# A change to a kernel

A Trainium2 kernel in raw Bass. Each change is traced through the code before it is run; then its result is given, and at the end why.

## The inputs

The reference program's inputs, by name, type and shape:

~~~text
L0_attn_x_bld: float32 [2, 1024, 128]
L0_attn_Wq: float32 [128, 16, 64]
L0_attn_Wkv_down: float32 [128, 32]
L0_attn_Wk_up: float32 [32, 16, 64]
L0_attn_Wv_up: float32 [32, 16, 64]
L0_attn_Wout: float32 [16, 64, 128]
L0_ffn_base_W: float32 [128, 128]
L0_ffn_base_b: float32 [128]
L0_ffn_shared_A: float32 [16, 128]
L0_ffn_shared_B: float32 [128, 16]
L0_ffn_routed_A: float32 [6, 16, 128]
L0_ffn_routed_B: float32 [6, 128, 16]
L0_ffn_router_W: float32 [6, 128]
L0_ffn_router_b: float32 [6]
L0_c: float32 [2, 128]
L0_wmod: float32 [128, 768]
L1_attn_in_proj_w: float32 [384, 128]
L1_attn_in_proj_b: float32 [384]
L1_attn_out_w: float32 [128, 128]
L1_attn_out_b: float32 [128]
L1_ffn_norm_w: float32 [128]
L1_ffn_w_macro: float32 [4, 128]
L1_ffn_w_micro: float32 [4, 2, 128]
L1_ffn_w1: float32 [8, 256, 128]
L1_ffn_w2: float32 [8, 128, 256]
L1_c: float32 [2, 128]
L1_wmod: float32 [128, 768]
~~~

## The kernel

This version passes the check below. Parts that the changes do not touch are left out, as marked.

~~~python
from contextlib import ExitStack
import numpy as np
import concourse.bass as bass
from concourse import mybir
F32 = mybir.dt.float32
F16 = mybir.dt.float16
BF16 = mybir.dt.bfloat16
ALU = mybir.AluOpType
ACT = mybir.ActivationFunctionType
AX = mybir.AxisListType
P = 128
B, L, D = 2, 1024, 128
T = B * L
NT = T // P
CH = 512
NC = T // CH
H0, C0, HD0 = 16, 32, 64
GR = 4
NG = B * H0 // GR
QB = L // P
NH, HD1, WIN, SHIFT = 8, 16, 64, 32
NGR, E1, F1 = 4, 8, 256
UP = 64.0
WARM = 16
NEG = -1e30
LN_EPS = 1e-5
SEGS = [(0, kb, kb * P) for kb in range(4)] + [(1, kb, max(0, kb - 4) * P) for kb in range(QB)]
SUB = len(SEGS)
DIAG = [k for k, (c, kb, q0) in enumerate(SEGS) if kb >= 4 * c]
PAIRS = SUB // 2
LAG, SUM_LAG = 2, 5
VALUES_FIRST = (1, 5)
BURSTS = [[(4, 0)], [(5, 0)], [(6, 0)], [(0, 0), (2, 0)], [(3, 0)], [(7, 0)], [(1, 0), (5, 1)], [(7, 1)],
          [(4, 1), (6, 1)]]
NB = len(BURSTS)
assert sorted(u for b in BURSTS for u in b) == [(i, h) for i in range(QB) for h in range(1 + (i >= 4))]
PRE, EXTRA = NB + 1, ((3, 1),)
SLOTS = ((8, 1), (10, 1), (0, 1), (1, 1), (2, 1), (4, 1), (5, 1), (6, 1), (7, 1))
STEPS = SUB * NG
TURN = 8
TAIL = NG - 2
def columns(m):
    at = 0
    for i, half in BURSTS[m % NB]:
        width = min(CH, (i + 1) * P - half * CH)
        yield i, half, at, width
        at += width
def burst_table():
    table, m = {}, PRE
    for t in range(STEPS):
        for part in range(2):
            if ((t % SUB, part) in SLOTS or (t, part) in EXTRA) and m < NB * NG:
                table[t, part] = m
                m += 1
    assert m == NB * NG
    return table
BURST_AT = burst_table()
def turn_of(t):
    return t // SUB + 1 if t % SUB == TURN and t // SUB + 1 < NG else None
def project_of(t):
    n = t // SUB - 2
    return n if t % SUB == TURN and 0 <= n < TAIL else None
def projected(g, c):
    return g // 2 * 2 + c
Q_LOTS = [(0, 1), (1, 2), (2, GR), (GR, NG)]
FFN_NORMS = [(n, c) for ns, h in (((3, 4), 0), ((3, 4), 1), ((5,), 0), ((5,), 1)) for n in ns
             for c in (2 * h, 2 * h + 1)]
UNITS = 2 * NC * E1
HALF = 2 * E1
AHEAD = 3
HB, HH = 4, 3
OUT_AT = [UNITS - 14, UNITS - 12, UNITS - 6]
ROUTE_AT = [5, 6, 8, 9, 10]
LAST_STAGE = 5
LATER_Q = [(n // 2, n % 2) for n in range(2, 2 * NG)]
def fills_of(k):
    return list(range(sum(SHARE[:k]), sum(SHARE[:k + 1])))
def later_q_of(k):
    return LATER_Q[2 * k:2 * k + 2] if k >= 0 else []
def program(nc, a, out):
    with ExitStack() as ctx:
        def sb(name, shape, dt=F32):
            return ctx.enter_context(nc.sbuf_tensor(name, shape, dt))
        def sem(name):
            return ctx.enter_context(nc.semaphore(name))
        bank = [ctx.enter_context(nc.psum_tensor(f"bank{i}", [P, CH], F32)) for i in range(2)]
        stT = ctx.enter_context(nc.psum_tensor("stT", [P, 2, 2 * CH], F32))
        bankY = ctx.enter_context(nc.psum_tensor("bankY", [P, CH], F32))
        bankM = ctx.enter_context(nc.psum_tensor("bankM", [P, CH], F32))
# ... lines 90 to 109 left out
        NR = R0 * (E0 + 1)
# ... lines 111 to 116 left out
        earlier = sb("earlier", [P, E0, E0])
# ... lines 118 to 130 left out
        def sa(name, shape, dt=F32):
            return attn.enter_context(nc.sbuf_tensor(name, shape, dt))
# ... lines 133 to 190 left out
        S = {n: sem(n) for n in (
# ... lines 192 to 199 left out
        N = {n: sem("n_" + n) for n in ("mean", "centred", "squared", "var", "ln", "rstd", "scaled", "h")}
        W = {n: sem("w_" + n) for n in (
# ... lines 202 to 208 left out
        E = {n: sem("e_" + n) for n in (
# ... lines 210 to 215 left out
        cw_dram = nc.dram_tensor("cw_rows", (2 * NC, E1, CH), F32).ap()
        block = ctx.enter_context(nc.Block())
        def norm_count(k, name, v):
            if k >= 3 and name in ("squared", "var", "ln", "rstd"):
                return NC * 3 + FFN_NORMS.index((k, v - 1)) + 1
            return NC * (k - (name == "mean")) + (2 if name == "h" and k == 3 else 0) + v
        def next_half(u):
            g = u // HALF + 1
            return (g // 2, g % 2, u % HALF) if 0 <= u and g < 4 else (0, 0, -1)
        def need(eng, s, v):
            if not isinstance(v, int) or v > 0:
                eng.wait_ge(s, v)
        def windows(eng, body):
            def slot(j):
                body(j, lambda d: (j - d, (j - d) % 2) if 0 <= j - d < NT else None)
            for j in range(6):
                slot(j)
            with eng.Fori(3, NT // 2) as n:
                for p in range(2):
                    body(2 * n + p, lambda d: (2 * n + p - d, (p + d) % 2))
            for j in range(NT, NT + LAST_STAGE):
                slot(j)
        def shifted_pieces(c):
            b, at = c // 2, (c % 2) * CH
            if at == 0:
                return [((b + 1) * L - SHIFT, b * L, SHIFT), (b * L, b * L + SHIFT, CH - SHIFT)]
            return [(b * L + at - SHIFT, b * L + at, CH)]
        def need_low(eng, u):
            if u >= 0:
                eng.wait_ge(E["hid_lo_odd" if u % 2 else "hid_lo_even"], u // 2 + 1)
        def q_bank(n):
            return quad[2 + n] if n < 2 else bank[n % 2][:]
        centred = [bank[0][:], bank[1][:], bankY[:], quad[0]]
        def probs_of(t):
            return (probs_b[t // 2 % 2] if t % 2 else probs_a[t // 2 % 3])
        def summed(eng, pp):
            eng.wait_ge(S["sums_ready"], 2 * pp + 2)
        def y_slot_free(eng, g, c):
            if g >= 3:
                eng.wait_ge(S["proj_done"], projected(g - 3, c) + 1)
        def sum_pieces(pp, hs):
            a, b = probs_of(2 * pp)[:, hs], probs_of(2 * pp + 1)[:, hs]
            qa, qb = SEGS[2 * pp % SUB][2], SEGS[(2 * pp + 1) % SUB][2]
            return a[:, :, qb - qa:CH - qa], b[:, :, 0:CH - qb]
        h2_count = sum(len(shifted_pieces(c)) for c in range(NC))
# ... lines 261 to 284 left out
            def place_queries(lot):
                g0, g1 = Q_LOTS[lot]
                sp.wait_ge(S["q_hi_ready"], 2 * g1)
                sp.wait_ge(*((S["q_lo_later"], 2 * g1 - 2) if lot else (S["q_lo_ready"], 2)))
                bq, g2, g3 = g0 // GR, g0 % GR, g0 % GR + g1 - g0
                for j in range(GR):
                    for row, src in ((0, q_hi), (C0, q_lo), (2 * C0, q_hi)):
                        sp.dma_start(q_st[row:row + C0, GR * g0 + j:GR * g1:GR, :],
                                     src[bq][C0 * j:C0 * j + C0, g2:g3, :]).then_inc(q_placed[lot], 16)
# ... lines 294 to 319 left out
        def _(pool):
# ... lines 321 to 363 left out
            def later_low(g, c):
                n, cs = 2 * g + c, slice(c * CH, (c + 1) * CH)
                pool.wait_ge(S["q_staged"], n - 1)
                pool.tensor_tensor(q_lo[g // GR][:, g % GR, cs], q_stage[n % 2], q_hi[g // GR][:, g % GR, cs],
                                   ALU.subtract).then_inc(S["q_lo_later"], 1)
            def normalise(g):
                pool.wait_ge(S["inv_ready"], 2 * g + 2)
                pool.wait_ge(S["y_moved"], 2 * g + 2)
                y_slot_free(pool, g, 1)
                pool.tensor_tensor(y_n[:, g % 3, 1, :], y_raw[:, 1, :], ln_sum[:, 1, :], ALU.mult)\
                    .then_inc(S["y_n1_ready"], 1)
            def mask(t):
                for hs in (slice(0, 2), slice(2, 4)):
                    pool.wait_ge(S["exp_done"], 4 * t + hs.stop)
                    pool.sem_inc(S["pool_passed"], 1)
                    tri = probs_of(t)[:, hs, 0:P]
                    pool.affine_select(out=tri, in_=tri, compare_op=ALU.is_ge, fill=0.0, base=0,
                                       pattern=[[0, 2], [1, P]], channel_multiplier=-1)\
                        .then_inc(S["masked"], 1)
            def add_pair(pp, hs):
                g, p = pp // PAIRS, pp % PAIRS
                pool.wait_ge(S["lat_done"], 2 * pp + 1)
                if 2 * p + 1 in DIAG:
                    pool.wait_ge(S["masked"], 16 * g + 2 * DIAG.index(2 * p + 1) + 2)
                else:
                    pool.wait_ge(S["exp_done"], 8 * pp + 8)
                a, b = sum_pieces(pp, hs)
                pool.tensor_tensor(a, a, b, ALU.add).then_inc(S["sums_ready"], 1)
            for g, c in LATER_Q:
                later_low(g, c)
            for t in range(STEPS + 2):
                if t % SUB == 6 and t > SUB:
                    normalise(t // SUB - 1)
                if 1 <= t <= STEPS and (t - 1) % SUB in DIAG:
                    mask(t - 1)
                pp = (t - 2) // 2
                if 0 <= pp < STEPS // 2:
                    add_pair(pp, slice(2 - 2 * (t % 2), 4 - 2 * (t % 2)))
            normalise(NG - 1)
            pool.wait_ge(S["x_updated"], NG)
            pool.memset(wx[:, :, 0:R0], 1.0).then_inc(W["consts_b"], 1)
            pool.wait_ge(N["h"], norm_count(2, "h", h2_count))
            pool.wait_ge(W["k_biased"], NC)
            def window(j, stage):
                if stage(2):
                    i, q = stage(2)
                    need(pool, W["v_product"], i - 1)
                    pool.sem_inc(S["pool_passed"], 1)
                    pool.tensor_copy(hwin[:, q, :], hT[:, bass.ds(i * P, P)]).then_inc(W["hwin_ready"], 1)
                if stage(0):
                    i, q = stage(0)
                    need(pool, W["s_product"], i - 1)
                    pool.sem_inc(S["pool_passed"], 1)
                    shape = [P, NH, WIN]
                    for w in range(2):
                        pool.tensor_tensor(kx[:, q, w],
                                           kT[:, bass.ds(i * P + w * WIN, WIN)].unsqueeze(1).broadcast_to(shape),
                                           head_of[:].unsqueeze(2).broadcast_to(shape), ALU.mult)\
                            .then_inc(W["k_ready"], 1)
            windows(pool, window)
            for u in range(1, UNITS, 2):
                pool.wait_ge(E["hid_hi"], u + 1)
                pool.tensor_tensor(hidh[:, u % HH, 1, :], hid[:, u % HB, :], hidh[:, u % HH, 0, :], ALU.subtract)\
                    .then_inc(E["hid_lo_odd"], 1)
        @block.tensor
        def _(pe):
            mm = pe.matmul
            pe.wait_ge(S["ident_step"], 2)
            for i in range(WARM):
                mm(bank[1][:, 0:P], identf[:], identf[:], start=True, stop=True)
            def turn_in(c):
                pe.wait_ge(x_loaded[c], 16)
                if c >= 2:
                    pe.wait_ge(S["xT_ready"], c - 1)
                for i in range(4):
                    m = pe.transpose(quad[c % 2][:, i * P:(i + 1) * P], x_rows[:, 4 * c + i, :], identf[:])
                m.then_inc(S["x_turned"], 1)
            def centre_in(c):
                pe.wait_ge(S["xT_ready"], c + 1)
                mm(centred[c], centre_w[:], xT[:, c * CH:(c + 1) * CH], start=True, stop=True).then_inc(N["centred"], 1)
            def var_in(c):
                pe.wait_ge(N["squared"], c + 1)
                if c >= 2:
                    pe.wait_ge(N["ln"], c - 1)
                mm(quad[2 + c % 2], mean_w[:], sq[:, c * CH:(c + 1) * CH], start=True, stop=True).then_inc(N["var"], 1)
            def modulations(lo, hi):
                for n in range(lo, hi):
                    m = mm(bankM[:, n * B:(n + 1) * B], wmod[:, n // 6, n % 6 * D:(n % 6 + 1) * D],
                           csil[:, 2, n // 6 * B:n // 6 * B + B], start=True, stop=True)
                return m
            turn_in(0)
            turn_in(1)
            pe.wait_ge(S["centre_w"], 2)
            centre_in(0)
            centre_in(1)
            turn_in(2)
            turn_in(3)
            pe.wait_ge(S["shift_loaded"], 16)
            pe.wait_ge(S["silu_ready"], 1)
            modulations(0, 2).then_inc(S["shift_product"], 1)
            pe.wait_ge(S["ident_step"], 5)
            var_in(0)
            var_in(1)
            centre_in(2)
            centre_in(3)
            pe.wait_ge(S["qk_loaded"], 16 * 6)
            for h in range(H0):
                m = mm(quad[1][:, h * C0:(h + 1) * C0], wqT[:, h, :], wkT[:, h, :], start=True, stop=True)
            m.then_inc(S["qk_product"], 1)
            var_in(2)
            var_in(3)
            def norm(k, x_ready, centre):
                def mean(c):
                    x_ready(pe, c)
                    if c >= 2:
                        pe.wait_ge(N["centred"], norm_count(k, "centred", c - 1))
                    mm(quad[c % 2], mean_w[:], xT[:, c * CH:(c + 1) * CH], start=True, stop=True)\
                        .then_inc(N["mean"], 1)
                def var(c):
                    pe.wait_ge(N["squared"], norm_count(k, "squared", c + 1))
                    if c >= 2:
                        pe.wait_ge(N["ln"], norm_count(k, "ln", c - 1))
                    mm(quad[2 + c % 2], mean_w[:], sq[:, c * CH:(c + 1) * CH], start=True, stop=True)\
                        .then_inc(N["var"], 1)
                for i in range(NC + 1):
                    if i < NC and centre:
                        mean(i)
                    if i >= 1:
                        var(i - 1)
            pe.wait_ge(S["qk_ready"], 1)
            def latents(c):
                pe.wait_ge(N["h"], norm_count(0, "h", c + 1))
                if c >= 2:
                    pe.wait_ge(S["lat_ready"], c - 1)
                    pe.wait_ge(S["lat_top"], c - 1)
                mm(bank[c % 2][:], wkv[:].rearrange("p r c -> p (r c)"), hT[:, c * CH:(c + 1) * CH],
                   start=True, stop=True).then_inc(S["lat_product"], 1)
            def queries(g, c):
                n = 2 * g + c
                b = g // GR
                if n < 2:
                    pe.wait_ge(N["h"], norm_count(0, "h", c + 1))
                if n == 2:
                    pe.wait_ge(S["lat_ready"], NC)
                    pe.wait_ge(S["lat_top"], NC)
                if n >= 4:
                    pe.wait_ge(S["q_staged"], n - 3)
                mm(q_bank(n), qk[:, (g % GR) * P:(g % GR + 1) * P],
                   hT[:, b * L + c * CH:b * L + (c + 1) * CH], start=True, stop=True).then_inc(S["q_product"], 1)
            pe.wait_ge(N["ln"], norm_count(0, "ln", NC))
            queries(0, 0)
            queries(0, 1)
            latents(0)
            latents(1)
            def latent_rows(part):
                if part == 0:
                    pe.wait_ge(N["h"], norm_count(0, "h", NC))
                for i in range(4 * part, 4 * part + 4):
                    m = mm(bankY[:, i * C0:(i + 1) * C0], hT[:, i * P:(i + 1) * P], wkv[:, 0, :], start=True, stop=True)
                if part == 3:
                    m.then_inc(S["latO_product"], 1)
            def value_weights():
                pe.wait_ge(S["w_attn_loaded"], 32)
                pe.wait_ge(S["ln_done"], 1)
                for g in range(H0 // GR):
                    for j in range(GR):
                        h = GR * g + j
                        m = mm(bankM[C0 * j:C0 * j + C0, g * D:(g + 1) * D], wvT[:, h, :], wo[:, h, :],
                               start=True, stop=True)
                m.then_inc(S["vo_product"], 1)
            def gate_products():
                pe.wait_ge(S["gate_loaded"], 32)
                pe.wait_ge(S["ln_done"], 3)
                for lo, hi in ((2, 7), (7, 12)):
                    m = modulations(lo, hi)
                    for i in range(2):
                        mm(bankM[:, P:CH], q_hi[0][:, 0, 0:P], q_hi[0][:, 0, P:CH], start=True, stop=True)
                m.then_inc(S["mod_product"], 1)
            def keep_clock(n):
                for i in range(n):
                    mm(bank[1][:], q_hi[0][:, 0, 0:P], q_hi[0][:, 0, 0:CH], start=True, stop=True)
            def burst(m):
                g = m // NB
                bq = g // GR
                if m % NB == 0:
                    pe.wait_ge(S["q_hi_ready"], 2 * g + 2)
                if m == 0:
                    pe.wait_ge(S["lat_hi"], NC // B)
                    pe.wait_ge(S["q_lo_ready"], 2)
                    pe.wait_ge(N["h"], norm_count(0, "h", NC))
                    pe.wait_ge(S["consts"], 7)
                else:
                    pe.wait_ge(S["max_taken"], m)
                parts = list(columns(m))
                diag = [at + width for i, half, at, width in parts if i // 4 == half]
                for i, half, at, width in parts:
                    k0 = bq * L + half * CH
                    for j in range(GR):
                        r = slice(C0 * j, C0 * j + C0)
                        last = mm(quad[j][:, at:at + width], q_hi[bq][r, g % GR, i * P:(i + 1) * P],
                                  lat_hi[r, k0:k0 + width], start=(at == 0), stop=(at + width == CH and not diag))
                for end in diag:
                    for j in range(GR):
                        last = mm(quad[j][:, end - P:end], identb[:], maskb[:], start=False, stop=(end == diag[-1]))
                last.then_inc(S["scores_ready"], 1)
            def turn_max(g):
                pe.wait_ge(S["row_max_ready"], g + 1)
                pe.transpose(quad[2][0:GR * QB, 0:P], row_max[:], identf[:]).then_inc(S["max_turned"], 1)
            def project(n):
                first, c = n // 2 * 2, n % 2
                to = bankM[:] if n < TAIL else quad[c]
                if n < TAIL:
                    pe.wait_ge(S["ln_done"], 2 * (n + 2) + 1)
                pe.wait_ge(S[("y_n0_ready", "y_n1_ready")[c]], first + 2)
                for g in (first, first + 1):
                    m = mm(to, vo[:, g % GR, :], y_n[:, g % 3, c, :], start=(g == first), stop=(g > first))
                m.then_inc(S["proj_done"], 1)
            def scores_t(t, part):
                g, k = t // SUB, t % SUB
                bq = g // GR
                c, kb, q0 = SEGS[k]
                if k == 0 and part == 0:
                    lot = next(i for i, (g0, g1) in enumerate(Q_LOTS) if g0 <= g < g1)
                    pe.wait_ge(q_placed[lot], 16 * 3 * GR)
                    pe.wait_ge(S["max_placed"], 16 * (g + 1))
                for j in (2 * part, 2 * part + 1):
                    e = 4 * t + j
                    if e >= 2:
                        pe.wait_ge(S["exp_done"], e - 1)
                    mm(bank[e % 2][:, 0:CH - q0], lat[0:97, bq * L + kb * P:bq * L + (kb + 1) * P],
                       q_st[0:97, GR * g + j, c * CH + q0:(c + 1) * CH], start=True, stop=True)\
                        .then_inc(S["st_ready"], 1)
            def values(t):
                g, k = t // SUB, t % SUB
                c, kb, q0 = SEGS[k]
                v = 2 * g + c
                if k in DIAG:
                    pe.wait_ge(S["masked"], 16 * g + 2 * DIAG.index(k) + 2)
                else:
                    pe.wait_ge(S["exp_done"], 4 * t + 4)
                if kb == 0 and v > 0:
                    pe.wait_ge(S["y_moved"], v)
                for j in range(GR):
                    m = mm(bankY[C0 * j:C0 * j + C0, q0:CH], latO[:, g // GR * QB + kb, :],
                           probs_of(t)[:, j, 0:CH - q0], start=(kb == 0), stop=(kb == 4 * c + 3))
                m.then_inc(S["lat_done"], 1)
            def sums(pp):
                g = pp // PAIRS
                c, kb, q0 = SEGS[2 * pp % SUB]
                v = 2 * g + c
                summed(pe, pp)
                if kb == 0 and v > 0:
                    pe.wait_ge(S["ln_done"], v)
                if kb == 0 and c == 1 and g < 2:
                    pe.wait_ge(S[("vo_ready", "gates_moved")[g]], 1)
                if kb == 0 and c == 1 and 0 <= g - 2 < TAIL:
                    pe.wait_ge(S["x_updated"], g - 1)
                for j in range(GR):
                    m = mm(bankM[C0 * j:C0 * j + C0, q0:CH], ones32[:], probs_of(2 * pp)[:, j, 0:CH - q0],
                           start=(kb == 0), stop=(kb == 4 * c + 2))
                m.then_inc(S["ones_done"], 1)
            for m in range(PRE):
                burst(m)
                if m == 0:
                    latents(2)
                    latents(3)
                for q in later_q_of(m - 1):
                    queries(*q)
                if 3 <= m < 7:
                    latent_rows(m - 3)
                if m == NB - 1:
                    pe.wait_ge(S["q_staged"], 2 * NG - 2)
                    keep_clock(10)
                    turn_max(0)
                    keep_clock(3)
                    pe.wait_ge(S["neg_max_ready"], 1)
            keep_clock(8)
            pe.wait_ge(S["lat_ready"], NC)
            pe.wait_ge(S["latO_ready"], 1)
            for t in range(STEPS + SUM_LAG):
                turned, drawn = turn_of(t), project_of(t)
                pp = (t - SUM_LAG) // 2 if t % 2 and t >= SUM_LAG else None
                first = t % SUB in VALUES_FIRST
                if first and 0 <= t - LAG < STEPS:
                    values(t - LAG)
                if t < STEPS:
                    scores_t(t, 0)
                if first and pp is not None:
                    sums(pp)
                if not first and 0 <= t - LAG < STEPS:
                    values(t - LAG)
                if (t, 0) in BURST_AT:
                    burst(BURST_AT[t, 0])
                if t < STEPS:
                    scores_t(t, 1)
                if not first and pp is not None:
                    sums(pp)
                if drawn is not None:
                    project(drawn)
                if t == TURN:
                    value_weights()
                if t == SUB + TURN:
                    gate_products()
                if turned is not None:
                    turn_max(turned)
                    pe.wait_ge(S["neg_max_ready"], turned + 1)
                if (t, 1) in BURST_AT:
                    burst(BURST_AT[t, 1])
            project(NG - 2)
            project(NG - 1)
            pe.wait_ge(S["x_updated"], NG)
            norm(1, lambda e, c: None, True)
            pe.wait_ge(W["small_loaded"], 16 * 12)
            for i in range(NT):
                if i % 4 == 0:
                    pe.wait_ge(N["h"], norm_count(1, "h", i // 4 + 1))
                m = mm(bank[0][:, i * E0:(i + 1) * E0], hT[:, i * P:(i + 1) * P], rw[:], start=True, stop=True)
            m.then_inc(W["logits"], 1)
            lowb, outb = (bank[1], bankY), (bankM, bank[0])
            def low(c):
                if c >= 2:
                    pe.wait_ge(W["low_ready"], c - 1)
                mm(lowb[c % 2][0:NR, :], downT[:], hT[:, c * CH:(c + 1) * CH], start=True, stop=True)\
                    .then_inc(W["low_product"], 1)
            low(0)
            low(1)
            pe.wait_ge(W["weights_ready"], 1)
            for c in range(NC):
                for i in range(4):
                    m = pe.transpose(quad[c][0:NR, i * P:(i + 1) * P], wx[:, 4 * c + i, :], identf[:])
                m.then_inc(W["wx_turned"], 1)
            for c in range(NC):
                if c >= 2:
# ... lines 697 to 711 left out
            def out_product(c):
                pe.wait_ge(W["o_ready"], 4 * (c + 1))
                if c >= 2:
                    pe.wait_ge(W["att_ready"], c - 1)
                mm(bank[c % 2][:], owT[:], oT[:, c * CH:(c + 1) * CH], start=True, stop=True)\
                    .then_inc(W["att_product"], 1)
# ... lines 718 to 770 left out
            def mean(c):
                pe.wait_ge(W["x_att"], (3, 3, 6, 6)[c])
                if c >= 2:
                    pe.wait_ge(N["centred"], norm_count(3, "centred", c - 1))
                mm(quad[c % 2], mean_w[:], xT[:, c * CH:(c + 1) * CH], start=True, stop=True).then_inc(N["mean"], 1)
            def var(k, c):
                pe.wait_ge(N["squared"], norm_count(k, "squared", c + 1))
                if k < 5:
                    pe.wait_ge(N["ln"], norm_count(k, "ln", c + 1) - 2)
                    to = quad[2 + c % 2]
                elif c % 2 == 0:
                    pe.wait_ge(E["cw_moved"], NC + c)
                    to = bankM[:]
                else:
                    pe.wait_ge(E["z"], c + 1)
                    to = bank[1][:]
                mm(to, mean_w[:], sq[:, c * CH:(c + 1) * CH], start=True, stop=True).then_inc(N["var"], 1)
            def logits(k, h):
                pe.wait_ge(E["xn"], NC * k + 2 * h + 2)
                need(pe, E["cw_moved"], NC * k + 2 * h)
                for i in range(NT // 2):
                    at = (NT // 2 * h + i) * P
                    m = mm(bankM[:, i * 12:(i + 1) * 12], xc[:, at:at + P], wrT[:], start=True, stop=True)
                m.then_inc(E["logits"], 1)
            def turn_weights(k, c):
                pe.wait_ge(E["weights_ready"], 2 * k + c // 2 + 1)
                if c % 2:
                    pe.wait_ge(E["cw_moved"], NC * k + c)
                for i in range(4):
                    m = pe.transpose(bankM[0:E1, i * P:(i + 1) * P], wts[:, 4 * (c % 2) + i, :], identf[:])
                m.then_inc(E["cw_turned"], 1)
            def turn_out(c):
                pe.wait_ge(x_final, c + 1)
                need(pe, S["out_rows"], c)
                for i in range(4):
                    m = pe.transpose(bankM[:, i * P:(i + 1) * P], xT[:, (4 * c + i) * P:(4 * c + i + 1) * P],
                                     identf[:])
                m.then_inc(S["out_turned"], 1)
# ... lines 809 to 868 left out
        def _(act):
            A = nc.scalar.activation
# ... lines 871 to 873 left out
            def copy_in(c):
                act.wait_ge(S["x_turned"], c + 1)
                A(xT[:, c * CH:(c + 1) * CH], quad[c % 2], ACT.Copy).then_inc(S["xT_ready"], 1)
            def square_in(c):
                act.wait_ge(N["centred"], c + 1)
                A(sq[:, c * CH:(c + 1) * CH], centred[c], ACT.Square).then_inc(N["squared"], 1)
            def inv_root_in(c):
                cs = slice(c * CH, (c + 1) * CH)
                act.wait_ge(N["var"], c + 1)
                A(rstd[:, cs], quad[2 + c % 2], ACT.Ln, bias=epsc[:, 0:1]).then_inc(N["ln"], 1)
                act.wait_ge(N["ln"], c + 1)
                A(rstd[:, cs], rstd[:, cs], ACT.Exp, scale=-0.5).then_inc(N["rstd"], 1)
# ... lines 886 to 912 left out
            def latents(c):
                act.wait_ge(S["lat_product"], c + 1)
                cs = slice(c * CH, (c + 1) * CH)
                A(lat_hi[:, cs], bank[c % 2][:], ACT.Copy).then_inc(S["lat_hi"], 1)
                A(lat[0:2 * C0, cs], bank[c % 2][0:2 * C0, :], ACT.Copy).then_inc(S["lat_top"], 1)
            def queries(g, c):
                n = 2 * g + c
                act.wait_ge(S["q_product"], n + 1)
                A(q_hi[g // GR][:, g % GR, c * CH:(c + 1) * CH], q_bank(n), ACT.Copy).then_inc(S["q_hi_ready"], 1)
                if n >= 2:
                    need(act, S["q_lo_later"], n - 3)
                    A(q_stage[n % 2], q_bank(n), ACT.Copy).then_inc(S["q_staged"], 1)
# ... lines 925 to 928 left out
            def exps(t, part):
                width = CH - SEGS[t % SUB][2]
                if part == 0:
                    if t % 2 == 0 and t >= 6:
# ... lines 933 to 940 left out
            def move_y(g, c):
                act.wait_ge(S["lat_done"], SUB * g + (4 if c == 0 else SUB))
                if g > 0:
                    act.wait_ge(S[("y_n0_ready", "y_n1_ready")[c]], g)
                A(y_raw[:, c, :], bankY[:], ACT.Copy).then_inc(S["y_moved"], 1)
            def log_sum(g, c):
                act.wait_ge(S["ones_done"], PAIRS * g + (2 if c == 0 else PAIRS))
                if g > 0:
                    act.wait_ge(S[("y_n0_ready", "y_n1_ready")[c]], g)
                A(ln_sum[:, c, :], bankM[:], ACT.Ln).then_inc(S["ln_done"], 1)
            def inverse(g, c):
                act.wait_ge(S["ln_done"], 2 * g + c + 1)
                A(ln_sum[:, c, :], ln_sum[:, c, :], ACT.Exp, scale=-1.0).then_inc(S["inv_ready"], 1)
            def negate_max(g):
                act.wait_ge(S["max_turned"], g + 1)
                if g > 0:
                    act.wait_ge(S["max_placed"], 16 * g)
                A(neg_max[:], quad[2][0:GR * QB, 0:P], ACT.Copy, scale=-1.0).then_inc(S["neg_max_ready"], 1)
# ... lines 959 to 963 left out
            for t in range(STEPS + SUM_LAG):
                g, k = t // SUB, t % SUB
                moved = {5: (g, 0), 1: (g - 1, 1)}.get(k)
                logged = {8: (g, 0), 4: (g - 1, 1)}.get(k)
# ... lines 968 to 1027 left out
            def square(k, c):
                if k == 3:
                    act.wait_ge(N["centred"], norm_count(3, "centred", c + 1))
                elif k == 4:
                    act.wait_ge(N["h"], norm_count(3, "h", c + 1))
                else:
                    act.wait_ge(E["z"], c + 1)
                cs = slice(c * CH, (c + 1) * CH)
                A(sq[:, cs], (xc if k == 3 else z)[:, cs], ACT.Square).then_inc(N["squared"], 1)
            def inv_root(k, c):
                cs = slice(c * CH, (c + 1) * CH)
                bank_v = quad[2 + c % 2] if k < 5 else (bankM, bank[1])[c % 2][:]
                act.wait_ge(N["var"], norm_count(k, "var", c + 1))
                A(rstd[:, cs], bank_v, ACT.Ln, bias=epsc[:, min(k, 4) - 3:min(k, 4) - 2]).then_inc(N["ln"], 1)
                act.wait_ge(N["ln"], norm_count(k, "ln", c + 1))
                A(rstd[:, cs], rstd[:, cs], ACT.Exp, scale=-0.5).then_inc(N["rstd"], 1)
            def xn_high(k, c):
                act.wait_ge(E["xn"], NC * k + c + 1)
                if k:
                    act.wait_ge(E["pre"], E1 * (c + 1))
                A(xnh[:, 0, c * CH:(c + 1) * CH], xc[:, c * CH:(c + 1) * CH], ACT.Copy).then_inc(E["xn_hi"], 1)
            def exp_logits(k, h):
                act.wait_ge(E["exp_in"], 2 * k + h + 1)
                A(pr[:, 0:NT // 2], lg[:, 0:NT // 2], ACT.Exp).then_inc(E["exp_out"], 1)
            def move_weights(k, c):
                act.wait_ge(E["cw_turned"], NC * k + c + 1)
                if k:
                    act.wait_ge(E["hid_w"], E1 * (c + 1))
                A(cT32[:, c * CH:(c + 1) * CH], bankM[0:E1, :], ACT.Copy).then_inc(E["cw_moved"], 1)
            def rows_out(c):
                act.wait_ge(S["out_turned"], c + 1)
                A(x_rows[:, 4 * c:4 * c + 4, :].rearrange("p n d -> p (n d)"), bankM[:], ACT.Copy)\
                    .then_inc(S["out_rows"], 1)
# ... lines 1061 to 1081 left out
            def silu(u):
                act.wait_ge(E["pre"], u + 1)
                A(stT[:, u % 2, :], stT[:, u % 2, :], ACT.Silu, scale=1.0 / UP).then_inc(E["act"], 1)
            def hidden_high(u):
                act.wait_ge(E["hid_w"], u + 1)
                need(act, E["y"], u - HH + 1)
                A(hidh[:, u % HH, 0, :], hid[:, u % HB, :], ACT.Copy).then_inc(E["hid_hi"], 1)
            for u in range(UNITS + 2):
                k, h, s = next_half(u - AHEAD) if u < UNITS else (0, 0, -1)
                if s == 0 and k == 1:
                    square(5, 2 * h)
                    square(5, 2 * h + 1)
                if s == 2 and k == 1:
                    act.preload_act_table_set("natural_log_exp_and_others")
                    inv_root(5, 2 * h)
                    inv_root(5, 2 * h + 1)
                if s == 4:
                    xn_high(k, 2 * h)
                    xn_high(k, 2 * h + 1)
                if s == 6:
                    exp_logits(k, h)
                if s in (11, 14):
                    move_weights(k, 2 * h + s // 14)
                if u - AHEAD - 1 in OUT_AT:
                    rows_out(OUT_AT.index(u - AHEAD - 1))
                if u >= 2:
                    hidden_high(u - 2)
                if u < UNITS:
                    silu(u)
            rows_out(NC - 1)
        def add_ffn(dve, V, c):
            dve.wait_ge(W["ffn_ready"], c + 1)
            cs = slice(c * CH, (c + 1) * CH)
            V.scalar_tensor_tensor(out=xT[:, cs], in0=ffn[:, c % 2, :], scalar=mod[:, 0, 5, c // 2:c // 2 + 1],
                                   in1=xT[:, cs], op0=ALU.mult, op1=ALU.add).then_inc(W["x_ffn"], 1)
        def shifted_pieces_back(c):
            b = c // 2
            if c % 2 == 0:
                return [(b * L + SHIFT, 0, CH)]
            return [(b * L + CH + SHIFT, 0, CH - SHIFT), (b * L, CH - SHIFT, SHIFT)]
        @block.vector
        def _(dve):
            chain = [0]
            dch = S["gate_step"]
            def link(ins):
                chain[0] += 1
                ins.then_inc(dch, 1)
                dve.wait_ge(dch, chain[0])
            V = nc.vector
            dve.wait_ge(S["csil_step"], 1)
            link(V.tensor_scalar(csil[:, 1, :], csil[:, 0, :], 1.0, None, ALU.add))
            link(V.reciprocal(csil[:, 1, :], csil[:, 1, :]))
            V.tensor_tensor(csil[:, 2, :], cT[:].rearrange("p l b -> p (l b)"), csil[:, 1, :], ALU.mult)\
                .then_inc(S["silu_ready"], 1)
            def centre(k):
                for c in range(NC):
                    cs = slice(c * CH, (c + 1) * CH)
                    dve.wait_ge(N["mean"], norm_count(k, "mean", c + 1))
                    V.tensor_tensor(xc[:, cs], xT[:, cs], quad[c % 2], ALU.subtract).then_inc(N["centred"], 1)
            modf = mod[:].rearrange("p l j b -> p (l j b)")
            dve.wait_ge(S["shift_product"], 1)
            link(V.tensor_copy(modf[:, 0:2 * B], bankM[:, 0:2 * B]))
            link(V.tensor_scalar(mod[:, 0, 1, :], mod[:, 0, 1, :], 1.0, None, ALU.add))
            for c in range(NC):
                cs = slice(c * CH, (c + 1) * CH)
                dve.wait_ge(N["rstd"], c + 1)
                V.scalar_tensor_tensor(out=xc[:, cs], in0=centred[c], scalar=mod[:, 0, 1, c // 2:c // 2 + 1],
                                       in1=rstd[:, cs], op0=ALU.mult, op1=ALU.mult).then_inc(N["scaled"], 1)
                dve.wait_ge(N["scaled"], c + 1)
                V.tensor_scalar(hT[:, cs], xc[:, cs], mod[:, 0, 0, c // 2:c // 2 + 1], None, ALU.add)\
                    .then_inc(N["h"], 1)
            def move_gates():
                dve.wait_ge(S["mod_product"], 1)
                V.tensor_copy(modf[:, 2 * B:12 * B], bankM[:, 2 * B:12 * B]).then_inc(S["gates_moved"], 1)
            def gates():
                dve.wait_ge(S["gates_moved"], 1)
                for l, j in ((0, 4), (1, 1), (1, 4)):
                    link(V.tensor_scalar(mod[:, l, j, :], mod[:, l, j, :], 1.0, None, ALU.add))
                for n, j in enumerate((2, 5)):
                    gate = mod[:, :, j, :]
                    link(V.tensor_scalar(sgn[:, n], gate, 0.0, 2.0, ALU.is_ge, ALU.mult))
                    link(V.tensor_scalar(sgn[:, n], sgn[:, n], -1.0, None, ALU.add))
                    link(V.tensor_tensor(gate, gate, sgn[:, n], ALU.mult))
                    link(V.tensor_scalar(gate, gate, 0.25, None, ALU.max))
                    link(V.tensor_tensor(gate, gate, sgn[:, n], ALU.mult))
            def norm(k, l, sh, sc, shifted=False):
                if k:
                    centre(k)
                for c in range(NC):
                    cs = slice(c * CH, (c + 1) * CH)
                    b = c // 2
                    dve.wait_ge(N["rstd"], norm_count(k, "rstd", c + 1))
                    V.scalar_tensor_tensor(out=xc[:, cs], in0=xc[:, cs], scalar=mod[:, l, sc, b:b + 1],
                                           in1=rstd[:, cs], op0=ALU.mult, op1=ALU.mult).then_inc(N["scaled"], 1)
                    dve.wait_ge(N["scaled"], norm_count(k, "scaled", c + 1))
                    for to, at, m in shifted_pieces(c) if shifted else [(c * CH, c * CH, CH)]:
                        V.tensor_scalar(hT[:, to:to + m], xc[:, at:at + m], mod[:, l, sh, b:b + 1], None, ALU.add)\
                            .then_inc(N["h"], 1)
            def latents(c):
                cs = slice(c * CH, (c + 1) * CH)
                dve.wait_ge(S["lat_hi"], c + 1)
                V.tensor_tensor(lat[64:96, cs], bank[c % 2][64:96, :], lat_hi[64:96, cs], ALU.subtract)\
                    .then_inc(S["lat_ready"], 1)
            def queries(g, c):
                n = 2 * g + c
                dve.wait_ge(S["q_hi_ready"], n + 1)
                cs = slice(c * CH, (c + 1) * CH)
                V.tensor_tensor(q_lo[g // GR][:, g % GR, cs], q_bank(n), q_hi[g // GR][:, g % GR, cs],
                                ALU.subtract).then_inc(S["q_lo_ready"], 1)
            queries(0, 0)
            queries(0, 1)
            latents(0)
            latents(1)
            def copy_latents():
                dve.wait_ge(S["latO_product"], 1)
                V.tensor_copy(latO[:], bankY[:].rearrange("p (n c) -> p n c", c=C0)).then_inc(S["latO_ready"], 1)
            def copy_weights():
                dve.wait_ge(S["vo_product"], 1)
                V.tensor_copy(vo[:].rearrange("p g d -> p (g d)"), bankM[:]).then_inc(S["vo_ready"], 1)
            dve.wait_ge(S["consts"], 7)
            def take(m):
                g = m // NB
                dve.wait_ge(S["scores_ready"], m + 1)
                parts = list(columns(m))
                if len(parts) == 2 and parts[0][3] == parts[1][3]:
                    u0, u1 = (half * QB + i for i, half, at, width in parts)
                    last = V.tensor_reduce(part_max[:, :, u0:u1 + 1:u1 - u0],
                                           heads_max.rearrange("p j (u t) -> p j u t", u=2), AX.X, ALU.max)
                else:
                    for i, half, at, width in parts:
                        u = half * QB + i
                        last = V.tensor_reduce(part_max[:, :, u:u + 1], heads_max[:, :, at:at + width], AX.X, ALU.max)
                last.then_inc(S["max_taken"], 1)
                if m % NB == NB - 1:
                    dve.wait_ge(S["max_taken"], m + 1)
                    if g > 0:
                        dve.wait_ge(S["max_turned"], g)
                    V.tensor_tensor(row_max[:].rearrange("p (j i) -> p j i", j=GR), part_max[:, :, 0:QB],
                                    part_max[:, :, QB:2 * QB], ALU.max).then_inc(S["row_max_ready"], 1)
            def update(n):
                b, c = n // GR, n % 2
                cs = slice(b * L + c * CH, b * L + (c + 1) * CH)
                dve.wait_ge(S["proj_done"], n + 1)
                V.scalar_tensor_tensor(out=xT[:, cs], in0=bankM[:] if n < TAIL else quad[c],
                                       scalar=mod[:, 0, 2, b:b + 1], in1=xT[:, cs], op0=ALU.mult, op1=ALU.add)\
                    .then_inc(S["x_updated"], 1)
            def normalise(g):
                dve.wait_ge(S["inv_ready"], 2 * g + 1)
                dve.wait_ge(S["y_moved"], 2 * g + 1)
                y_slot_free(dve, g, 0)
                V.tensor_tensor(y_n[:, g % 3, 0, :], y_raw[:, 0, :], ln_sum[:, 0, :], ALU.mult)\
                    .then_inc(S["y_n0_ready"], 1)
            for m in range(PRE):
                take(m)
                if m == 0:
                    latents(2)
                    latents(3)
                if m == NB - 2:
                    copy_latents()
            for t in range(STEPS):
                if t == TURN + 1:
                    copy_weights()
                if t == SUB + TURN + 1:
                    move_gates()
                    gates()
                if project_of(t) is not None:
                    update(project_of(t))
                for part in range(2):
                    if (t, part) in BURST_AT:
                        take(BURST_AT[t, part])
                if t % SUB == 1 and t > SUB:
                    normalise(t // SUB - 1)
            normalise(NG - 1)
            update(NG - 2)
            update(NG - 1)
            chain2 = [0]
            def then(ins):
                chain2[0] += 1
                ins.then_inc(W["dchain"], 1)
                dve.wait_ge(W["dchain"], chain2[0])
            def softmax_in(x, k):
                g, n = x.shape[2], x.shape[3]
                m = st[:, k, :, 0:g]
                then(V.tensor_reduce(m, x, AX.X, ALU.max))
                then(V.tensor_tensor(x, x, m.unsqueeze(3).broadcast_to([P, NT, g, n]), ALU.subtract))
            def softmax_out(x, k):
                g, n = x.shape[2], x.shape[3]
                m = st[:, k, :, 0:g]
                then(V.tensor_reduce(m, x, AX.X, ALU.add))
                then(V.reciprocal(m, m))
                then(V.tensor_tensor(x, x, m.unsqueeze(3).broadcast_to([P, NT, g, n]), ALU.mult))
            def top_two(x, w, tiny):
                n = x.shape[2]
                g = gt[:, :, 0:n * n].rearrange("p t (e f) -> p t e f", e=n)
                q = eq[:, :, 0:n * n].rearrange("p t (e f) -> p t e f", e=n)
                other = x.unsqueeze(2).broadcast_to([P, NT, n, n])
                own = x.unsqueeze(3).broadcast_to([P, NT, n, n])
                then(V.tensor_tensor(g, other, own, ALU.is_gt))
                then(V.tensor_tensor(q, other, own, ALU.is_equal))
                then(V.tensor_tensor(q, q, earlier[:, 0:n, 0:n].unsqueeze(1).broadcast_to([P, NT, n, n]), ALU.mult))
                then(V.tensor_tensor(g, g, q, ALU.add))
                r = rank[:, :, 0:n]
                then(V.tensor_reduce(r, g, AX.X, ALU.add))
                then(V.tensor_scalar(r, r, 1.5, None, ALU.is_lt))
                then(V.tensor_tensor(w, x, r, ALU.mult))
                s1 = st[:, 4, :, 0:1]
                then(V.tensor_reduce(s1, w.unsqueeze(2), AX.X, ALU.add))
                then(V.tensor_scalar(s1, s1, tiny, None, ALU.add))
                then(V.reciprocal(s1, s1))
                then(V.tensor_tensor(w, w, s1.broadcast_to([P, NT, n]), ALU.mult))
            norm(1, 0, 3, 4)
            dve.wait_ge(W["logits"], 1)
            l0 = lg[:, :, 0:E0]
            then(V.tensor_tensor(l0, bank[0][:, 0:NT * E0].rearrange("p (t e) -> p t e", e=E0),
                                 rb[:].unsqueeze(1).broadcast_to([P, NT, E0]), ALU.add))
            softmax_in(l0.unsqueeze(2), 0)
            V.tensor_copy(st[:, 5, :, 0:1], st[:, 0, :, 0:1]).then_inc(W["exp_in"], 1)
            dve.wait_ge(W["exp_out"], 1)
            dve.wait_ge(W["pchain"], 11)
            softmax_out(pr[:, :, 0:E0].unsqueeze(2), 1)
            top_two(pr[:, :, 0:E0], wts[:, :, 0:E0], 1e-6)
            dve.wait_ge(W["consts_b"], 1)
            V.tensor_copy(wx[:, :, R0:NR].rearrange("p t (e r) -> p t e r", r=R0),
                          wts[:, :, 0:E0].unsqueeze(3).broadcast_to([P, NT, E0, R0])).then_inc(W["weights_ready"], 1)
            lowb = (bank[1], bankY)
            for c in range(NC):
                dve.wait_ge(W["low_product"], c + 1)
                dve.wait_ge(W["wxT_ready"], c + 1)
                if c >= 2:
                    dve.wait_ge(W["ffn_product"], c - 1)
                V.tensor_tensor(lowr[:, c % 2, :], lowb[c % 2][0:NR, :], wxT[:, c * CH:(c + 1) * CH], ALU.mult)\
                    .then_inc(W["low_ready"], 1)
                if c >= 1:
                    add_ffn(dve, V, c - 1)
            add_ffn(dve, V, NC - 1)
            then(V.tensor_scalar(bq_s[:], bqkv[:, 0:1], HD1 ** -0.5, None, ALU.mult))
            V.tensor_scalar(ga2[:], mod[:, 1, 2, :], 2.0, None, ALU.mult).then_inc(W["prep"], 1)
            norm(2, 1, 0, 1, shifted=True)
            dve.wait_ge(W["bias_product"], 1)
            V.tensor_tensor(ob_v[:], bank[0][:, 2 * P:2 * P + 1], ob[:], ALU.add).then_inc(W["prep"], 1)
            for n, (dst, src) in enumerate(((w1h, w1), (w2h, w2))):
                dve.wait_ge(W["w_hi"], n + 1)
                V.scalar_tensor_tensor(out=dst[:, 1, :], in0=src, scalar=UP, in1=dst[:, 0, :],
                                       op0=ALU.mult, op1=ALU.subtract).then_inc(W["w_lo"], 1)
            def window(j, stage):
                if stage(5):
                    i, q = stage(5)
                    dve.wait_ge(W["o_product"], i + 1)
                    o = (bankY, bankM)[q]
                    V.reciprocal(inv_w[:, q, :], o[:, P:2 * P]).then_inc(W["inv_ready"], 1)
                    dve.wait_ge(W["inv_ready"], i + 1)
                    V.tensor_tensor(oT[:, bass.ds(i * P, P)], o[:, 0:P], inv_w[:, q, :], ALU.mult)\
                        .then_inc(W["o_ready"], 1)
                if stage(1):
                    i, q = stage(1)
                    s4 = quad[q].rearrange("p (h k) -> p h k", h=NH)
                    dve.wait_ge(W["s_product"], i + 1)
                    V.tensor_reduce(mx[:, q, :], s4, AX.X, ALU.max).then_inc(W["max_ready"], 1)
                    dve.wait_ge(W["max_ready"], i + 1)
                    need(dve, W["exp_ready"], i - 1)
                    V.tensor_tensor(sub[:, q], s4, mx[:, q, :].unsqueeze(2).broadcast_to([P, NH, WIN]),
                                    ALU.subtract).then_inc(W["sub_ready"], 1)
            windows(dve, window)
            def add_attention(c):
                dve.wait_ge(W["att_ready"], c + 1)
                b = c // 2
                for to, at, m in shifted_pieces_back(c):
                    V.scalar_tensor_tensor(out=xT[:, to:to + m], in0=ffn[:, c % 2, at:at + m],
                                           scalar=ga2[:, b:b + 1], in1=xT[:, to:to + m], op0=ALU.mult,
                                           op1=ALU.add).then_inc(W["x_att"], 1)
            def centre_chunk(c):
                cs = slice(c * CH, (c + 1) * CH)
                dve.wait_ge(N["mean"], norm_count(3, "mean", c + 1))
                V.tensor_tensor(xc[:, cs], xT[:, cs], quad[c % 2], ALU.subtract).then_inc(N["centred"], 1)
            def modulate(c):
                cs, b = slice(c * CH, (c + 1) * CH), c // 2
                dve.wait_ge(N["rstd"], norm_count(3, "rstd", c + 1))
                V.scalar_tensor_tensor(out=xc[:, cs], in0=xc[:, cs], scalar=mod[:, 1, 4, b:b + 1],
                                       in1=rstd[:, cs], op0=ALU.mult, op1=ALU.mult).then_inc(N["scaled"], 1)
                dve.wait_ge(N["scaled"], norm_count(3, "scaled", c + 1))
                V.tensor_scalar(z[:, cs], xc[:, cs], mod[:, 1, 3, b:b + 1], None, ALU.add).then_inc(N["h"], 1)
            def rms(k, c):
                cs = slice(c * CH, (c + 1) * CH)
                dve.wait_ge(N["rstd"], norm_count(4 + k, "rstd", c + 1))
                V.scalar_tensor_tensor(out=xc[:, cs], in0=z[:, cs], scalar=nw[:], in1=rstd[:, cs],
                                       op0=ALU.mult, op1=ALU.mult).then_inc(E["xn"], 1)
            def xn_low(k, c):
                cs = slice(c * CH, (c + 1) * CH)
                dve.wait_ge(E["xn_hi"], NC * k + c + 1)
                V.tensor_tensor(xnh[:, 1, cs], xc[:, cs], xnh[:, 0, cs], ALU.subtract).then_inc(E["xn_lo"], 1)
            def both(*ins):
                chain2[0] += len(ins)
                for i in ins:
                    i.then_inc(W["dchain"], 1)
                dve.wait_ge(W["dchain"], chain2[0])
            HT = NT // 2
            lgh, prh = lg[:, 0:HT], pr[:, 0:HT]
            macro, micro = prh[:, :, 0:NGR], prh[:, :, NGR:12].rearrange("p t (g e) -> p t g e", e=2)
            stm, stu, best, den, first = st[:, 0, 0:HT, 0:1], st[:, 1, 0:HT], st[:, 2, 0:HT], st[:, 3, 0:HT], \
                st[:, 5, 0:HT]
            gth = gt[:, 0:HT, 0:NGR * NGR].rearrange("p t (e f) -> p t e f", e=NGR)
            eqh = eq[:, 0:HT, 0:NGR * NGR].rearrange("p t (e f) -> p t e f", e=NGR)
            rk, total = rank[:, 0:HT, 0:NGR], st[:, 4, 0:HT, 0:1]
            w4 = wts[:, 0:HT].rearrange("p t (g e) -> p t g e", e=2)
            wide = [P, HT, NGR, NGR]
            def route(k, h, step):
                if step == 0:
                    dve.wait_ge(E["logits"], 2 * k + h + 1)
                    both(V.tensor_copy(lgh, bankM[:, 0:HT * 12].rearrange("p (t e) -> p t e", e=12)))
                    lm, lu = lgh[:, :, 0:NGR], lgh[:, :, NGR:12].rearrange("p t (g e) -> p t g e", e=2)
                    both(V.tensor_reduce(stm, lm.unsqueeze(2), AX.X, ALU.max),
                         V.tensor_reduce(stu, lu, AX.X, ALU.max))
                    both(V.tensor_tensor(lm, lm, stm.broadcast_to([P, HT, NGR]), ALU.subtract))
                    V.tensor_tensor(lu, lu, stu.unsqueeze(3).broadcast_to([P, HT, NGR, 2]), ALU.subtract)\
                        .then_inc(E["exp_in"], 1)
                if step == 1:
                    dve.wait_ge(E["exp_out"], 2 * k + h + 1)
                    both(V.tensor_reduce(stm, macro.unsqueeze(2), AX.X, ALU.add),
                         V.tensor_reduce(stu, micro, AX.X, ALU.add))
                    both(V.reciprocal(stm, stm), V.reciprocal(stu, stu))
# ... lines 1402 to 1423 left out
            def add_mixed(q):
                cs = slice(q % NC * CH, (q % NC + 1) * CH)
                dve.wait_ge(E["y"], E1 * (q + 1))
                V.scalar_tensor_tensor(out=z[:, cs], in0=bank[q % 2][:], scalar=1.0 / UP, in1=z[:, cs],
                                       op0=ALU.mult, op1=ALU.add).then_inc(E["z"], 1)
            def final(c):
                cs = slice(c * CH, (c + 1) * CH)
                dve.wait_ge(E["z"], NC + c + 1)
                V.scalar_tensor_tensor(out=xT[:, cs], in0=z[:, cs], scalar=mod[:, 1, 5, c // 2:c // 2 + 1],
                                       in1=xT[:, cs], op0=ALU.mult, op1=ALU.add).then_inc(x_final, 1)
# ... lines 1434 to 1456 left out
            def weigh_hidden(u):
                dve.wait_ge(E["act"], u + 1)
                need_low(dve, u - HB)
                dve.wait_ge(cw_spread[u // E1 % 2][u % E1], 16 * (u // (2 * E1) + 1))
                halves = "p (f t) -> p f t"
                V.tensor_tensor(hid[:, u % HB, :].rearrange(halves, f=2), stT[:, u % 2, :].rearrange(halves, f=2),
                                cbw[u // E1 % 2][:, u % E1, :].unsqueeze(1).broadcast_to([P, 2, CH]), ALU.mult)\
                    .then_inc(E["hid_w"], 1)
            def hidden_low(u):
                dve.wait_ge(E["hid_hi"], u + 1)
                V.tensor_tensor(hidh[:, u % HH, 1, :], hid[:, u % HB, :], hidh[:, u % HH, 0, :], ALU.subtract)\
                    .then_inc(E["hid_lo_even"], 1)
# ... lines 1469 to 1491 left out
def kernel(**inputs):
# ... lines 1493 to 1514 left out
    for name, x in lay.items():
        x = np.ascontiguousarray(x)
        arrays[f"in_{name}"] = x
        args[name] = nc.dram_tensor(f"in_{name}", x.shape, mybir.dt.from_np(x.dtype), kind="ExternalInput").ap()
    out = nc.dram_tensor("out", (B, L, D), F32, kind="ExternalOutput").ap()
# ... lines 1520 to 1523 left out
~~~

## The check

Each version is built for the chip and then run in the instruction-level simulator with its race detector on. The run must end, and the outputs must be finite and agree with the reference within bounds. A version can fail by a data race, a semaphore race, a deadlock, NaN or inf, wrong values, a read of memory that it has not written, or a refusal by the build. The simulator fills memory that was never written with NaN and refuses most reads of bytes that still belong to an earlier tile.

## Change 1, to the kernel above

~~~diff
--- before.py
+++ after.py
@@ -1239,10 +1239,11 @@
                 if m == NB - 2:
                     copy_latents()
             for t in range(STEPS):
-                if t == TURN + 1:
+                if t == TURN:
                     copy_weights()
-                if t == SUB + TURN + 1:
+                if t == SUB + TURN:
                     move_gates()
+                if t == SUB + TURN + 2:
                     gates()
                 if project_of(t) is not None:
                     update(project_of(t))
~~~

### Trace

1. The hunks, in order.
 - `copy_weights()` moves on Vector from t == 9 to t == 8. It reads bankM, writes `vo`, waits `vo_product`, increments `vo_ready`.
 - `move_gates()` moves from t == 21 to t == 20. It reads `bankM[:, 4:24]`, writes `modf[:, 4:24]`, waits `mod_product`, increments `gates_moved`.
 - `gates()` moves from t == 21 to t == 22, under its own `if`. It works on `mod` and `sgn` in SBUF with the `gate_step` chain.

2. Burst numbering. SUB = 12, TURN = 8, NB = 9, PRE = 10. The slots give m = 10, 11, 12 at t = 0, 1, 2; 13 at t = 3 (EXTRA); 14 to 17 at t = 4 to 7; 18 at (8,1); 19 at (10,1); 20, 21, 22 at t = 12, 13, 14; 23 to 26 at t = 16 to 19; 27 at (20,1). Bursts 17 and 26 end groups 1 and 2, so Vector has issued `row_max_ready` 2 and 3 before t = 8 and t = 20.

3. Can the early `copy_weights` deadlock? At t = 8 TensorE issues `scores_t(8, 0)`, `values(6)`, `scores_t(8, 1)`, `value_weights()`, `turn_max(1)`, then burst 18. Vector formerly waited at this trip in `take(18)` for `scores_ready` 19, which comes after `value_weights` in TensorE's queue. Waiting for `vo_product` first asks for something earlier in that queue. `turn_max(1)` needs `row_max_ready` 2, already given by `take(17)`. No cycle forms.

4. Is bankM quiet during the `vo` copy? In `value_weights`, `m` is the last of 16 matmuls and `m.then_inc(S["vo_product"], 1)` sits on it; nothing else there writes bankM afterwards. The next writer is `sums(2)` at t = 9: segment 4, c = 1, kb = 0, g = 0, so it waits `vo_ready` 1. ScalarE's read for `log_sum(0, 0)` precedes it through `ln_done` 1. That copy stays ordered.

5. Can `move_gates` at t = 20 deadlock? TensorE runs `gate_products()` before `turn_max(2)` and burst 27. Vector already waited for burst 27 in this trip, and `turn_max(2)` needs `take(26)` from t = 19. `gate_products` needs `ln_done` 3; the third log needs `ones_done` 8, given by `sums(7)` at t = 19, and `y_n0_ready` 1 from t = 13. Progress holds here too.

6. Is bankM quiet during the gate copy? The producer reads `for lo, hi in ((2, 7), (7, 12)): m = modulations(lo, hi)` followed by `for i in range(2): mm(bankM[:, P:CH], ...)`, and then `m.then_inc(S["mod_product"], 1)`. The filler results are not assigned to `m`. On the second pass `m` is the modulation for n = 11, columns 22:24; two 384-column fillers are issued after it. The increment therefore fires at the end of that modulation, with both fillers still to write `bankM[:, 128:512]`.

7. What held Vector back before? In the old order, `take(27)` at (20,1) waited `scores_ready` 28. Burst 27 follows both fillers, and the Trainium skill's TensorE page says matmuls complete in program order, so that wait covered them. `move_gates` came after at t = 21. In the new order, Vector finishes `take(26)`, finds no `project_of(20)` work ahead, and waits only `mod_product` 1. The last earlier Vector wait is `scores_ready` 27, from burst 26 at t = 19, which says nothing about the fillers.

8. Do the accesses clash? The columns differ, 4:24 against 128:512, but both lie in the 2 KiB bank bankM and both cover all four quadrants. The Trainium skill's PSUM page states that a TensorE write and a VectorE read on one bank and quadrant collide even at disjoint columns, and that reads can return wrong data. `sums(8)` at t = 21 waits `gates_moved`, but that protects only later writes; the fillers have no such wait.

9. Does delaying `gates()` hurt? It waits `gates_moved` 1, and its `link` counts keep their order. The first printed reader of the attention gate is `update(0)` at t = 32, after the chain closes. `modf[:, 4:24]` is not what the first norm reads (columns 0:4). This closes.

10. Weighing: neither `vo` nor the deferred gate arithmetic shows a fault, and no deadlock appears. The unordered pair is the two trailing fillers on TensorE against the `move_gates` read of bankM. Nothing orders them on any schedule, and Vector is likely parked on `mod_product` just as the fillers start. The forecast is a PSUM bank conflict reported as a data race.

Verdict before the run: it fails with a data race (chance of passing: 5 in 100).

### Result

The version failed with a data race.

~~~text
PsumBankConflict: PSUM bank conflict (core 0): DVE READ(bankM) and the earlier PE WRITE(bankM) both use PSUM bank 7, partitions 0-31, and nothing orders them: the earlier instruction is PE instruction #579 and engine DVE is only synchronized with PE instructions through #577.
Prior Instruction I-1996 :  PE Matmult out=[dt.float32@bankM_set+128:[[512, 128], [1, 384]]] in=[dt.float16@q_hi0_set+128:[[4096, 128], [1, 384]], dt.float16@q_hi0_set:[[4096, 128], [1, 128]]] start_tensor_calc=True stop_tensor_calc=True tile_size=(128, 128) tile_position=(0, 0) 
Current Instruction I-7134 : DVE TensorCopy wait:S[mod_product]>=1 out=[dt.float32@mod_set+4:[[24, 128], [1, 20]]] in=[dt.float32@bankM_set+4:[[512, 128], [1, 20]]]  update:S[gates_moved]++1
~~~

## Trying a fix

Steps 6 to 8 found it: DVE is synchronized through PE #577, the `m` behind `mod_product`, while the conflicting write of bankM at +128 is a filler, #579. The count can come from the last filler, so that the earlier `move_gates` can stay.

~~~diff
--- before.py
+++ after.py
@@ -538,5 +538,5 @@
                     m = modulations(lo, hi)
                     for i in range(2):
-                        mm(bankM[:, P:CH], q_hi[0][:, 0, 0:P], q_hi[0][:, 0, P:CH], start=True, stop=True)
+                        m = mm(bankM[:, P:CH], q_hi[0][:, 0, 0:P], q_hi[0][:, 0, P:CH], start=True, stop=True)
                 m.then_inc(S["mod_product"], 1)
             def keep_clock(n):
~~~

`mod_product` still rises once, now after the second pass's last filler, and matmuls complete in order, so the gate copy follows every write of bankM by `gate_products`. The fillers carry no wait, so no cycle arises, and `sums(8)` still waits for `gates_moved`. The `vo` copy follows its last matmul, and `gates()` finishes before `update(0)`. The remaining risk is a left-out reader of the gates before t = 22, which seems small. Chance of passing: 94 in 100.

The patched version passed the check.

The run confirms that counting `mod_product` on the last filler removes the reported conflict and that the rest passes; the patched version was not run on a chip. It cures the fault. It gives up only the overlap of the gate copy with the two trailing fillers. A wait in `move_gates()` for `scores_ready` 28 would also order the pair, but later, behind burst 27. The moved `copy_weights()` and delayed `gates()` were not tested alone.

## Why change 1 failed

The deciding rule comes from the Trainium skill's PSUM page and the message: accesses by two engines to one bank and quadrant need ordering, even at disjoint columns. Before the change, the wait in `take(27)` stood ahead of the gate copy and covered the fillers. The page measures wrong reads and error status 1004 when such accesses overlap, so a chip is exposed to harm too; this version's overlap there was not run.

The trace in hindsight. Steps 6 and 7 decided it: step 6 found the increment two matmuls too early, and step 7 found the lost cover of `take(27)`. One sentence of step 7 is inexact: `scores_ready` 27 is not the last earlier Vector wait, since `take(26)` closes a group and then waits `max_taken` 27 and `max_turned` 2. The first is Vector's own and the second comes from `turn_max(1)` at t = 8, so neither covers the fillers and the conclusion stands. The message settles the pair, filler against gate copy. It does not itself prove the earlier move of `copy_weights()` sound, but the patched version leaves that move in place and passes, as it does the delayed `gates()`, which agrees with steps 3, 4, 5 and 9 in the simulator.

To carry over. When a PSUM read is moved ahead of another wait on the same engine, check which matmul carries the semaphore it still waits on, and whether any later matmul, even a filler on other columns, writes the same bank in a quadrant that the read touches with nothing to order it against the read.
